# A change to a kernel

A Trainium2 kernel in Tile. Each change is traced through the code before it is run; then its result is given, and at the end why.

## The inputs

From the reference program:

~~~python
kernel_name = 'mk_adj_preln_d2_adj_512_5e125e'
~~~

The reference program's inputs, by name, type and shape:

~~~text
x: float32 [128, 128, 512]
adj: float32 [128, 128, 128]
L0_gnn_W1: float32 [1024, 512]
L0_gnn_b1: float32 [1024]
L0_gnn_gamma: float32 [1024]
L0_gnn_beta: float32 [1024]
L0_gnn_W2: float32 [512, 1024]
L0_gnn_b2: float32 [512]
L1_gnn_W: float32 [512, 1024]
~~~

## The kernel

This version passes the check below.

~~~python
from contextlib import ExitStack
import concourse.bass as bass
import concourse.tile as tile
from concourse import mybir
from concourse._compat import with_exitstack
FP = mybir.dt.float32
AF = mybir.ActivationFunctionType
ALU = mybir.AluOpType
AX = mybir.AxisListType
PSUM = bass.MemoryType.PSUM
DRAM = bass.MemoryType.DRAM
EPS_LN = 1e-5
EPS_DEG = 1e-6
TINY = 1.1754943508222875e-38
@with_exitstack
def gnn_kernel(
    ctx: ExitStack,
    tc: tile.TileContext,
    x: bass.AP,
    adj: bass.AP,
    w1t: bass.AP,
    b1: bass.AP,
    gamma: bass.AP,
    beta: bass.AP,
    w2t: bass.AP,
    b2: bass.AP,
    wt: bass.AP,
    out: bass.AP,
):
    nc = tc.nc
    N, C, D = x.shape
    DH = w1t.shape[1]
    P = 128
    B = 32
    Q = P // B
    KD, KH = D // P, DH // P
    NP = N // 2
    assert C == P and D == 512 and DH == 2 * D and N % 2 == 0
    ADD, SUB, MUL, MAX = ALU.add, ALU.subtract, ALU.mult, ALU.max
    const = ctx.enter_context(tc.tile_pool(name="const", bufs=1))
    pool = ctx.enter_context(tc.tile_pool(name="pool", bufs=2))
    dram = ctx.enter_context(tc.tile_pool(name="dram", bufs=3, space=DRAM))
    psum = ctx.enter_context(tc.tile_pool(name="psum", bufs=6, space=PSUM))
    def bank(name):
        return psum.tile([P, 512], FP, tag="w", name=name)
    def small_bank(name):
        return psum.tile([P, 512], FP, tag="n", name=name, bufs=2)
    X, ADJ, ADJB = {}, {}, {}
    def load_blocks(dst, src):
        for j in range(Q):
            nc.sync.dma_start(
                out=dst[B * j : B * (j + 1)].rearrange("b g (i a) -> b g i a", a=B),
                in_=src.rearrange("g (i b) (j a) -> j b g i a", b=B, a=B)[j],
            )
    def load(p):
        pair = slice(2 * p, 2 * p + 2)
        X[p] = pool.tile([P, 2, D], FP, tag="x", name="x_t", bufs=4)
        ADJB[p] = pool.tile([P, 2, P], FP, tag="adjb", name="adjb")
        ADJ[p] = pool.tile([P, 2, P], FP, tag="adj", name="adj_t")
        nc.sync.dma_start(out=X[p], in_=x[pair].rearrange("g c d -> c g d"))
        load_blocks(ADJB[p], adj[pair])
        nc.sync.dma_start(out=ADJ[p], in_=adj[pair].rearrange("g c e -> c g e"))
    b1_bc = const.tile([P, DH], FP, name="b1_bc")
    b2_bc = const.tile([P, D], FP, name="b2_bc")
    gb = const.tile([P, 2, KH], FP, name="gb")
    eps = const.tile([P, 1], FP, name="eps")
    nc.vector.memset(eps, EPS_LN)
    def operands(tag, k, n):
        return {m: const.tile([P, k, n], FP, name=tag + m)
                for m in ("b11", "b21", "b22", "t1", "t2", "t3", "t4")}
    w1, w2, w3 = operands("w1", 2, 512), operands("w2", 4, 256), operands("w3", 2, 512)
    BLOCKS = (("b11", 0, 0), ("b21", 1, 0), ("t3", 0, 1), ("b22", 1, 1))
    def load_w1():
        for m, rows, cols in BLOCKS:
            nc.scalar.dma_start(
                out=w1[m],
                in_=w1t[256 * rows : 256 * rows + 256, 512 * cols : 512 * cols + 512]
                .rearrange("(k p) h -> p k h", p=P))
    def load_small():
        for jj in range(Q):
            for i, v in enumerate((beta, gamma)):
                nc.sync.dma_start(
                    out=gb[B * jj : B * (jj + 1), i].rearrange("a (l h) -> a l h", h=2),
                    in_=v.rearrange("(l a) (j h) -> j a l h", a=B, j=Q)[jj])
        nc.sync.dma_start(out=b2_bc, in_=b2.partition_broadcast(P))
    def vector_of(i, k):
        c = 2 * (k % 4) + k // 4
        return gb[:, i, c : c + 1]
    def load_w2():
        for jj in range(Q):
            src = w2t.rearrange("(j k a) o -> j a k o", j=Q, a=B)[jj]
            for m, rows, cols in BLOCKS:
                nc.sync.dma_start(
                    out=w2[m][B * jj : B * (jj + 1)],
                    in_=src[:, 4 * rows : 4 * rows + 4, 256 * cols : 256 * cols + 256])
    def load_w3():
        for jj in range(Q):
            src = wt.rearrange("(n j k a) o -> j a n k o", n=2, j=Q, a=B)[jj]
            for m, rows, cols in BLOCKS:
                nc.gpsimd.dma_start(out=w3[m][B * jj : B * (jj + 1)],
                                    in_=src[:, cols, 2 * rows : 2 * rows + 2, :])
    def weight_sums(w, eng):
        eng.tensor_tensor(w["t1"], w["t3"], w["b11"], SUB)
        nc.gpsimd.tensor_tensor(w["t3"], w["b22"], w["t3"], SUB)
        eng.tensor_tensor(w["t2"], w["b22"], w["t1"], SUB)
        eng.tensor_tensor(w["t4"], w["b21"], w["t2"], SUB)
    c0 = const.tile([P, D], FP, name="c0")
    def beta_products():
        pc = bank("pc")
        for k in range(KH):
            betas = pool.tile([P, P], FP, tag="betas", name="betas")
            nc.vector.tensor_copy(betas, vector_of(0, k).to_broadcast([P, P]))
            for cols, ms in enumerate((("b11", "b21"), ("t3", "b22"))):
                nc.tensor.matmul(pc[:, 256 * cols : 256 * cols + 256], betas,
                                 w2[ms[k // 4]][:, k % 4, :], start=(k == 0 and cols == 0),
                                 stop=(k == KH - 1), skip_group_check=True)
        nc.vector.tensor_copy(c0, pc)
    def scale_w2(m, rows):
        for k in range(4):
            nc.scalar.activation(w2[m][:, k, :], w2[m][:, k, :], AF.Copy,
                                 scale=vector_of(1, 4 * rows + k))
    def ln_stats(src, mv, tag):
        width = src.shape[-1]
        st = pool.tile([P, width // 512, 6], FP, tag=tag + "st", name="st")
        for i in range(width // 512):
            nc.vector.bn_stats(st[:, i, :], src[:, i * 512 : (i + 1) * 512])
        nc.vector.bn_aggr(mv, st.rearrange("p i s -> p (i s)"))
    def ln_scale(mv, tag):
        sd = pool.tile([P, 2], FP, tag=tag + "sd", name="sd")
        nc.scalar.activation(sd, mv[:, :, 1], AF.Sqrt, bias=eps)
        rs = pool.tile([P, 2, 2], FP, tag=tag + "rs", name="rs")
        nc.vector.reciprocal(rs[:, 0, :], sd)
        nc.vector.scalar_tensor_tensor(rs[:, 1, :], mv[:, :, 0], -1.0, rs[:, 0, :], MUL, MUL)
        return rs
    def seven(w, left, kk, n, hooks, fill):
        A, Bb, Cc = bank("pA"), bank("pB"), bank("pC")
        A, Bb, Cc = A[:, :n], Bb[:, :n], Cc[:, :n]
        def product(dst, lhs, rhs, first):
            for k in range(kk):
                nc.tensor.matmul(dst, left[lhs](k), w[rhs][:, k, :], start=(first and k == 0),
                                 stop=(k == kk - 1), skip_group_check=True)
        for name, dst, lhs, rhs, first in (
            ("p1", A, "a11", "b11", True),
            ("p2", Bb, "a12", "b21", True),
            ("p6", A, "s2", "t2", False),
            ("p5", Cc, "s1", "t1", True),
            ("p7", A, "s3", "t3", False),
            ("fill", None, None, None, None),
            ("p4", A, "a22", "t4", False),
            ("p3", Cc, "s4", "b22", False),
        ):
            if dst is None:
                for f in fill:
                    f()
            else:
                product(dst, lhs, rhs, first)
            if hooks["bg"]:
                for f in hooks["bg"].pop(0):
                    f()
            if name in hooks:
                hooks[name](A, Bb, Cc)
    MV, RS = {}, {}
    HT, ANT, SB, S, DN = ({} for _ in range(5))
    H0, L1, R, NT, L2, G, X1, H3, H3T, L3, GB, OP, PZ, PS = ({} for _ in range(14))
    def stats(p, kind, g):
        if (kind, p) not in MV:
            MV[kind, p] = pool.tile([P, 2, 2], FP, tag=f"mv{kind}", name="mv")
        src = R[p][g] if kind == 2 else (X if kind == 1 else X1)[p][:, g, :]
        ln_stats(src, MV[kind, p][:, g, :], f"l{kind}")
    def scales(p, kind):
        RS[kind, p] = ln_scale(MV.pop((kind, p)), f"l{kind}")
    def prep_adj(p):
        a = ADJ.pop(p)
        deg = pool.tile([P, 2], FP, tag="deg", name="deg")
        nc.vector.tensor_reduce(deg, a, AX.X, ADD)
        nc.vector.tensor_scalar(deg, deg, EPS_DEG, None, MAX)
        nc.vector.reciprocal(deg, deg)
        nc.vector.tensor_tensor(a, a, deg.unsqueeze(2).to_broadcast([P, 2, P]), MUL)
        d = dram.tile([2, P, P], FP, tag="and", name="an_scratch")
        nc.sync.dma_start(out=d.rearrange("g c e -> c g e"), in_=a)
        anb = pool.tile([P, 2, P], FP, tag="anb", name="anb", bufs=1)
        load_blocks(anb, d)
        ANT[p] = anb
    def prep_incidence(p, part):
        if part == 0:
            at = pool.tile([P, 2, P], FP, tag="ht", name="adjt", bufs=1)
            nc.vector.transpose(at.rearrange("p g c -> p (g c)"),
                                ADJB.pop(p).rearrange("p g c -> p (g c)"))
            SB[p] = pool.tile([P, 2, P + 1], FP, tag="sb", name="sb", bufs=1)
            nc.vector.tensor_copy(SB[p][:, :, P : P + 1], at[:, :, 0:1])
            nc.vector.tensor_scalar(at, at, 0.0, None, ALU.not_equal)
            HT[p] = at
            return
        cnt = pool.tile([P, 2], FP, tag="cnt", name="cnt")
        nc.vector.tensor_reduce(cnt, HT[p], AX.X, ADD)
        nc.vector.tensor_scalar(cnt, cnt, 1.0, None, MAX)
        nc.vector.reciprocal(cnt, cnt)
        nc.vector.tensor_tensor(SB[p][:, :, :P], HT[p], cnt.unsqueeze(2).to_broadcast([P, 2, P]), MUL)
    def prep_norm(p, g):
        rs = RS[1, p]
        if p not in H0:
            H0[p] = pool.tile([P, 2, D], FP, tag="h0", name="h0", bufs=1)
        nc.scalar.activation(H0[p][:, g, :], X[p][:, g, :], AF.Relu,
                             bias=rs[:, 1, g : g + 1], scale=rs[:, 0, g : g + 1])
    def residual(p, g):
        nc.gpsimd.tensor_tensor(X[p][:, g, :], X[p][:, g, :], H0[p][:, g, :], ADD)
        nc.gpsimd.tensor_tensor(X[p][:, g, :], X[p][:, g, :], b2_bc, ADD)
    def prep_ant(p):
        anb = ANT[p]
        ANT[p] = pool.tile([P, 2, P], FP, tag="ant", name="ant", bufs=4)
        nc.vector.transpose(ANT[p].rearrange("p g c -> p (g c)"), anb.rearrange("p g c -> p (g c)"))
    def node_matrix(p):
        ps = small_bank("ps_s")
        sb, ht = SB.pop(p), HT.pop(p)
        for g in range(2):
            nc.tensor.matmul(ps[:, g * 256 : g * 256 + P + 1], ht[:, g, :], sb[:, g, :],
                             start=True, stop=True)
        v = ps.rearrange("p (g c) -> p g c", g=2)
        S[p] = pool.tile([P, 2, P], FP, tag="s", name="s", bufs=3)
        nc.scalar.activation(S[p], v[:, :, :P], AF.Copy)
        inv = pool.tile([P, 2], FP, tag="inv", name="inv")
        nc.vector.tensor_scalar(inv, v[:, :, P], TINY, None, MAX)
        nc.vector.reciprocal(inv, inv)
        DN[p] = pool.tile([P, 2], FP, tag="dinv", name="dinv", bufs=4)
        nc.vector.scalar_tensor_tensor(DN[p], v[:, :, P], 0.0, inv, ALU.is_gt, MUL)
    def left_tiles(tag, names, k):
        return {m: pool.tile([P, k, P], FP, tag=tag + m, name=tag + m, bufs=1) for m in names}
    def chunked(tiles):
        return {m: (lambda k, t=t: t[:, k, :]) for m, t in tiles.items()}
    def conv1_nodes(p):
        h = H0[p]
        pz = []
        for g in range(2):
            z = small_bank("pz")
            for k in range(KD):
                nc.tensor.matmul(z[:, k * P : (k + 1) * P], h[:, g, k * P : (k + 1) * P],
                                 S[p][:, g, :], start=True, stop=True)
            pz.append(z.rearrange("p (k c) -> p k c", k=KD))
        PZ[p] = pz
    def conv1_left(p):
        pz = PZ.pop(p)
        l = left_tiles("z", ("a11", "a12", "a22", "s1", "s2", "s3", "s4"), 2)
        nc.scalar.activation(l["a11"], pz[0][:, :2], AF.Copy)
        nc.scalar.activation(l["a22"], pz[1][:, 2:], AF.Copy)
        nc.scalar.activation(l["a12"], pz[0][:, 2:], AF.Copy)
        nc.vector.tensor_tensor(l["s1"], pz[1][:, :2], l["a22"], ADD)
        nc.vector.tensor_tensor(l["s3"], l["a11"], pz[1][:, :2], SUB)
        nc.gpsimd.tensor_tensor(l["s2"], l["s1"], l["a11"], SUB)
        nc.gpsimd.tensor_tensor(l["s4"], l["a12"], l["s2"], SUB)
        L1[p] = chunked(l)
    def conv1_weights(p, bg, fill):
        dn = DN[p]
        ra, rb = (pool.tile([P, DH], FP, tag="r", name="r", bufs=3) for _ in range(2))
        R[p] = [ra, rb]
        lo, hi = slice(0, 512), slice(512, 1024)
        da, db = dn[:, 0:1], dn[:, 1:2]
        stt = nc.vector.scalar_tensor_tensor
        def p7(A, Bb, Cc):
            nc.scalar.activation(rb[:, hi], A, AF.Copy, scale=db)
            stt(rb[:, hi], Cc, db, rb[:, hi], MUL, ADD)
            nc.gpsimd.tensor_tensor(rb[:, hi], rb[:, hi], b1_bc[:, hi], ADD)
        def p3(A, Bb, Cc):
            stt(ra[:, hi], Cc, da, ra[:, hi], MUL, ADD)
            for h in (lo, hi):
                nc.gpsimd.tensor_tensor(ra[:, h], ra[:, h], b1_bc[:, h], ADD)
        seven(w1, L1.pop(p), 2, 512, {
            "bg": bg,
            "p1": lambda A, Bb, Cc: nc.scalar.activation(ra[:, lo], A, AF.Copy, scale=da),
            "p2": lambda A, Bb, Cc: stt(ra[:, lo], Bb, da, ra[:, lo], MUL, ADD),
            "p6": lambda A, Bb, Cc: nc.scalar.activation(ra[:, hi], A, AF.Copy, scale=da),
            "p7": p7,
            "p4": lambda A, Bb, Cc: stt(rb[:, lo], A, db, b1_bc[:, lo], MUL, ADD),
            "p3": p3,
        }, fill)
    def inner_relu(p, g):
        nc.scalar.activation(R[p][g], R[p][g], AF.Relu)
    def inner_norm(p, g):
        rs = RS[2, p]
        nc.scalar.activation(R[p][g], R[p][g], AF.Identity, bias=rs[:, 1, g : g + 1],
                             scale=rs[:, 0, g : g + 1])
    def inner_transpose(p, g):
        t = pool.tile([P, Q, B, KH], FP, tag="bt", name="bt", bufs=1)
        nc.vector.transpose(t.rearrange("p j b k -> p j k b"),
                            R[p][g].rearrange("p (j k b) -> p j k b", j=Q, k=KH))
        d = dram.tile([P, DH], FP, tag="nd", name="n_scratch")
        nc.sync.dma_start(out=d, in_=t.rearrange("p j b k -> p (j b k)"))
        nt = pool.tile([P, P, KH], FP, tag="nt", name="nt")
        for jj in range(Q):
            nc.sync.dma_start(
                out=nt[B * jj : B * (jj + 1)].rearrange("a (i b) k -> a i (b k)", b=B),
                in_=d.rearrange("(i a) (j e) -> j a i e", a=B, j=Q)[jj])
        NT[p, g] = nt
    def conv2_left(p, *names):
        if p not in L2:
            L2[p] = {m: pool.tile([P, 4, P], FP, tag="n" + m, name="n" + m, bufs=1)
                     for m in ("a11", "a12", "a22", "s1", "s2", "s3", "s4")}
        l = L2[p]
        na, nb = (NT[p, g].rearrange("p c k -> p k c") if (p, g) in NT else None for g in range(2))
        tt, copy = nc.vector.tensor_tensor, nc.scalar.activation
        for m in names:
            if m == "a11":
                copy(l[m], na[:, :4], AF.Copy)
            elif m == "a12":
                copy(l[m], na[:, 4:], AF.Copy)
            elif m == "a22":
                copy(l[m], nb[:, 4:], AF.Copy)
            elif m == "s1":
                tt(l[m], nb[:, :4], nb[:, 4:], ADD)
            elif m == "s2":
                tt(l[m], l["s1"], l["a11"], SUB)
            elif m == "s3":
                tt(l[m], na[:, :4], nb[:, :4], SUB)
            elif m == "s4":
                nc.gpsimd.tensor_tensor(l[m], l["a12"], l["s2"], SUB)
    def conv2_weights(p, bg, fill):
        G[p] = g = pool.tile([P, 2, D], FP, tag="g", name="g", bufs=1)
        lo, hi = slice(0, 256), slice(256, 512)
        tt, copy = nc.vector.tensor_tensor, nc.scalar.activation
        def p7(A, Bb, Cc):
            copy(g[:, 1, hi], A, AF.Copy)
            tt(g[:, 1, hi], Cc, g[:, 1, hi], ADD)
            nc.gpsimd.tensor_tensor(g[:, 1, hi], g[:, 1, hi], c0[:, hi], ADD)
        def p3(A, Bb, Cc):
            tt(g[:, 0, hi], Cc, g[:, 0, hi], ADD)
            nc.gpsimd.tensor_tensor(g[:, 0, :], g[:, 0, :], c0, ADD)
        seven(w2, chunked(L2.pop(p)), 4, 256, {
            "bg": bg,
            "p1": lambda A, Bb, Cc: copy(g[:, 0, lo], A, AF.Copy),
            "p2": lambda A, Bb, Cc: tt(g[:, 0, lo], Bb, g[:, 0, lo], ADD),
            "p6": lambda A, Bb, Cc: copy(g[:, 0, hi], A, AF.Copy),
            "p7": p7,
            "p4": lambda A, Bb, Cc: tt(g[:, 1, lo], A, c0[:, lo], ADD),
            "p3": p3,
        }, fill)
    def conv2_nodes(p):
        g, s = G.pop(p), S.pop(p)
        for i in (1, 0):
            py = small_bank("py")
            nc.tensor.matmul(py, s[:, i, :], g[:, i, :], start=True, stop=True)
            PS[p, i] = py
    def conv2_out(p, g):
        if p not in X1:
            X1[p] = pool.tile([P, 2, D], FP, tag="x1", name="x1")
        nc.vector.scalar_tensor_tensor(X1[p][:, g, :], PS.pop((p, g)), DN[p][:, g : g + 1],
                                       X[p][:, g, :], MUL, ADD)
    def layer1_norm(p, g):
        rs = RS[3, p]
        if p not in H3:
            H3[p] = pool.tile([P, 2, D], FP, tag="h3", name="h3", bufs=1)
        nc.scalar.activation(H3[p][:, g, :], X1[p][:, g, :], AF.Relu,
                             bias=rs[:, 1, g : g + 1], scale=rs[:, 0, g : g + 1])
    def layer1_transpose(p, g):
        t = pool.tile([P, Q, B, KD], FP, tag="hbt", name="hbt")
        nc.vector.transpose(t.rearrange("p j b k -> p j k b"),
                            H3[p][:, g, :].rearrange("p (j k b) -> p j k b", j=Q, k=KD))
        d = dram.tile([P, D], FP, tag="hd", name="h_scratch")
        nc.sync.dma_start(out=d, in_=t.rearrange("p j b k -> p (j b k)"))
        if p not in H3T:
            H3T[p] = pool.tile([P, 2, P, KD], FP, tag="h3t", name="h3t", bufs=1)
        for jj in range(Q):
            nc.sync.dma_start(
                out=H3T[p][B * jj : B * (jj + 1), g].rearrange("a (i b) k -> a i (b k)", b=B),
                in_=d.rearrange("(i a) (j e) -> j a i e", a=B, j=Q)[jj])
    def layer1_left(p):
        t = H3T.pop(p)
        na, nb = (t[:, g].rearrange("p c k -> p k c") for g in range(2))
        l = left_tiles("h", ("s1", "s2", "s3", "s4"), 2)
        nc.vector.tensor_tensor(l["s1"], nb[:, :2], nb[:, 2:], ADD)
        nc.vector.tensor_tensor(l["s3"], na[:, :2], nb[:, :2], SUB)
        nc.gpsimd.tensor_tensor(l["s2"], l["s1"], na[:, :2], SUB)
        nc.gpsimd.tensor_tensor(l["s4"], na[:, 2:], l["s2"], SUB)
        L3[p] = chunked(l) | {
            "a11": lambda k: t[:, 0, :, k],
            "a12": lambda k: t[:, 0, :, 2 + k],
            "a22": lambda k: t[:, 1, :, 2 + k],
        }
    def layer1_weights(p, bg, fill):
        GB[p] = gb_t = pool.tile([P, 2, D], FP, tag="gb", name="gb_t", bufs=1)
        o = pool.tile([P, D], FP, tag="oa", name="oa", bufs=1)
        tt, copy = nc.vector.tensor_tensor, nc.scalar.activation
        def p7(A, Bb, Cc):
            copy(gb_t[:, 1, :], A, AF.Copy)
            tt(gb_t[:, 1, :], Cc, gb_t[:, 1, :], ADD)
        def p3(A, Bb, Cc):
            tt(gb_t[:, 0, :], Cc, gb_t[:, 0, :], ADD)
            OP[p] = A, Bb, o
        seven(w3, L3.pop(p), 2, 512, {
            "bg": bg,
            "p1": lambda A, Bb, Cc: copy(o, A, AF.Copy),
            "p6": lambda A, Bb, Cc: copy(gb_t[:, 0, :], A, AF.Copy),
            "p7": p7,
            "p3": p3,
        }, fill)
    def aggregate(p):
        A, Bb, o = OP[p]
        g, an = GB.pop(p), ANT.pop(p)
        nc.tensor.matmul(A, an[:, 1, :], g[:, 1, :], start=False, stop=True, skip_group_check=True)
        nc.tensor.matmul(Bb, an[:, 0, :], g[:, 0, :], start=False, stop=True, skip_group_check=True)
    def finish(p):
        A, Bb, o = OP.pop(p)
        x1 = X1[p]
        nc.vector.scalar_tensor_tensor(x1[:, 1, :], A, 0.0, x1[:, 1, :], MAX, ADD)
        nc.vector.tensor_tensor(o, Bb, o, ADD)
        nc.vector.scalar_tensor_tensor(x1[:, 0, :], o, 0.0, x1[:, 0, :], MAX, ADD)
        nc.sync.dma_start(out=out[2 * p : 2 * p + 2].rearrange("g c d -> c g d"), in_=x1)
    def at(p, f, *a):
        return [lambda: f(p, *a)] if 0 <= p < NP else []
    def run(stage, p, bg, fill):
        if 0 <= p < NP:
            stage(p, bg, fill)
            return
        for i, fs in enumerate(bg):
            for f in (fill if i == 5 else []) + fs:
                f()
    def first(t):
        run(conv1_weights, t, [
            at(t + 2, load) + at(t - 2, stats, 3, 1) + at(t - 1, conv2_left, "a11")
            + at(t - 2, stats, 3, 0),
            at(t - 2, scales, 3) + at(t - 1, conv2_left, "a12", "s3"),
            at(t - 2, layer1_norm, 1) + at(t - 1, conv2_left, "s2", "s4"),
            at(t - 2, layer1_norm, 0) + at(t - 2, layer1_transpose, 1),
            at(t - 2, layer1_transpose, 0),
            [],
            at(t - 3, finish),
            at(t - 1, conv2_left, "a22") + at(t + 1, prep_ant),
        ], at(t - 3, aggregate) + at(t + 1, node_matrix))
    def second(t, adj_of=None):
        run(conv2_weights, t - 1, [
            at(t, inner_relu, 1) + at(t + 2 if adj_of is None else adj_of, prep_adj),
            at(t, stats, 2, 1),
            at(t, inner_relu, 0) + at(t - 2, layer1_left),
            at(t + 1, prep_norm, 0) + at(t, stats, 2, 0),
            at(t, scales, 2) + at(t + 1, prep_norm, 1),
            at(t, inner_norm, 1) + at(t + 2, prep_incidence, 0),
            at(t + 1, conv1_left),
            at(t, inner_norm, 0) + at(t, inner_transpose, 1),
        ], at(t + 1, conv1_nodes))
    def third(t):
        run(layer1_weights, t - 2, [
            at(t + 2, prep_incidence, 1) + at(t + 1, residual, 1),
            at(t, inner_transpose, 0) + at(t + 1, residual, 0),
            at(t + 2, stats, 1, 0),
            at(t + 2, stats, 1, 1),
            at(t + 2, scales, 1),
            [],
            at(t - 1, conv2_out, 1) + at(t - 1, conv2_out, 0),
            at(t, conv2_left, "s1"),
        ], at(t - 1, conv2_nodes))
    def head():
        load_w1()
        load(0)
        nc.sync.dma_start(out=b1_bc, in_=b1.partition_broadcast(P))
        load(1)
        load_w2()
        load_small()
        for g in range(2):
            stats(0, 1, g)
        scales(0, 1)
        prep_incidence(0, 0)
        prep_incidence(0, 1)
        for g in range(2):
            prep_norm(0, g)
        node_matrix(0)
        conv1_nodes(0)
        weight_sums(w1, nc.vector)
        conv1_left(0)
        conv1_weights(0, [
            at(0, residual, 1) + at(0, residual, 0) + at(1, prep_incidence, 0),
            at(1, prep_incidence, 1),
            at(1, stats, 1, 0),
            at(1, stats, 1, 1) + at(1, scales, 1),
            at(0, prep_adj) + at(2, load),
            at(1, prep_norm, 1),
            at(1, prep_norm, 0),
            [],
        ], at(1, node_matrix))
        conv1_nodes(1)
        conv1_left(1)
        inner_relu(0, 1)
        stats(0, 2, 1)
        inner_relu(0, 0)
        stats(0, 2, 0)
        scales(0, 2)
        beta_products()
        for g in (1, 0):
            inner_norm(0, g)
            inner_transpose(0, g)
        conv1_weights(1, [
            [lambda: scale_w2("b11", 0)] + at(0, prep_ant),
            at(2, prep_incidence, 0) + at(2, prep_incidence, 1) + at(1, prep_adj) + at(3, load),
            [lambda: scale_w2("t3", 0)] + at(2, stats, 1, 0),
            at(2, stats, 1, 1) + at(2, scales, 1),
            [lambda: scale_w2("b22", 1)] + at(1, residual, 1) + at(1, residual, 0),
            [lambda: scale_w2("b21", 1)],
            [lambda: weight_sums(w2, nc.vector)],
            at(1, prep_ant),
        ], at(2, node_matrix))
        conv2_left(0, "a11", "a12", "s1", "s3", "s2", "s4", "a22")
        second(1, 2)
        load_w3()
        weight_sums(w3, nc.gpsimd)
        prep_ant(2)
        prep_adj(3)
        third(1)
    def tail(t):
        p = t - 1
        conv2_nodes(p)
        run(layer1_weights, t - 2, [
            [],
            at(p, conv2_out, 1) + at(p, conv2_out, 0) + at(p, stats, 3, 1) + at(p, stats, 3, 0),
            at(p, scales, 3),
            at(p, layer1_norm, 1) + at(p, layer1_norm, 0),
            at(p, layer1_transpose, 1) + at(p, layer1_transpose, 0),
            [],
            [],
            [],
        ], [])
        aggregate(t - 2)
        layer1_left(p)
        finish(t - 2)
        layer1_weights(p, [[]] * 8, [])
        aggregate(p)
        finish(p)
    with tc.manual_schedule():
        head()
        for t in range(2, NP):
            first(t)
            second(t)
            third(t)
        first(NP)
        second(NP)
        tail(NP)
_OUT = ((128, 128, 512), "float32")
def kernel(x, adj, L0_gnn_W1, L0_gnn_b1, L0_gnn_gamma, L0_gnn_beta, L0_gnn_W2, L0_gnn_b2, L1_gnn_W):
    import numpy as np
    import concourse.bacc as bacc
    from concourse.bass_utils import run_bass_kernel_spmd
    given = {
        "x": np.asarray(x),
        "adj": np.asarray(adj),
        "w1t": np.asarray(L0_gnn_W1).T,
        "b1": np.asarray(L0_gnn_b1),
        "gamma": np.asarray(L0_gnn_gamma).reshape(-1, 128).T,
        "beta": np.asarray(L0_gnn_beta).reshape(-1, 128).T,
        "w2t": np.asarray(L0_gnn_W2).T,
        "b2": np.asarray(L0_gnn_b2),
        "wt": np.asarray(L1_gnn_W).T,
    }
    nc = bacc.Bacc("TRN2", target_bir_lowering=False, num_devices=1)
    arrays, args = {}, []
    for name, a in given.items():
        a = np.ascontiguousarray(a)
        arrays[f"in_{name}_dram"] = a
        args.append(nc.dram_tensor(f"in_{name}_dram", a.shape, mybir.dt.from_np(a.dtype), kind="ExternalInput").ap())
    shape, dtype = _OUT
    args.append(nc.dram_tensor("out_dram", shape, mybir.dt.from_np(np.dtype(dtype)), kind="ExternalOutput").ap())
    with tile.TileContext(nc) as tc:
        gnn_kernel(tc, *args)
    r = run_bass_kernel_spmd(nc, [arrays], core_ids=[0])
    return r.results[0]["out_dram"]
~~~

## The check

Each version is built for the chip and then run in the instruction-level simulator with its race detector on. The run must end, and the outputs must be finite and agree with the reference within bounds. A version can fail by a data race, a semaphore race, a deadlock, NaN or inf, wrong values, a read of memory that it has not written, or a refusal by the build. The simulator fills memory that was never written with NaN and refuses most reads of bytes that still belong to an earlier tile. Tile gives a tile its slot at its first write; tiles of one tag take their slots in the order in which the code first writes them, while other ready work may be reordered; a deadlock over slots is found when the kernel is built.

## Change 1, to the kernel above

~~~diff
--- before.py
+++ after.py
@@ -46,19 +46,19 @@
     def small_bank(name):
         return psum.tile([P, 512], FP, tag="n", name=name, bufs=2)
     X, ADJ, ADJB = {}, {}, {}
-    def load_blocks(dst, src):
+    def load_blocks(dst, src, queue=nc.sync):
         for j in range(Q):
-            nc.sync.dma_start(
+            queue.dma_start(
                 out=dst[B * j : B * (j + 1)].rearrange("b g (i a) -> b g i a", a=B),
                 in_=src.rearrange("g (i b) (j a) -> j b g i a", b=B, a=B)[j],
             )
-    def load(p):
+    def load(p, queue=nc.sync):
         pair = slice(2 * p, 2 * p + 2)
         X[p] = pool.tile([P, 2, D], FP, tag="x", name="x_t", bufs=4)
         ADJB[p] = pool.tile([P, 2, P], FP, tag="adjb", name="adjb")
         ADJ[p] = pool.tile([P, 2, P], FP, tag="adj", name="adj_t")
         nc.sync.dma_start(out=X[p], in_=x[pair].rearrange("g c d -> c g d"))
-        load_blocks(ADJB[p], adj[pair])
+        load_blocks(ADJB[p], adj[pair], queue)
         nc.sync.dma_start(out=ADJ[p], in_=adj[pair].rearrange("g c e -> c g e"))
     b1_bc = const.tile([P, DH], FP, name="b1_bc")
     b2_bc = const.tile([P, D], FP, name="b2_bc")
@@ -82,7 +82,6 @@
                 nc.sync.dma_start(
                     out=gb[B * jj : B * (jj + 1), i].rearrange("a (l h) -> a l h", h=2),
                     in_=v.rearrange("(l a) (j h) -> j a l h", a=B, j=Q)[jj])
-        nc.sync.dma_start(out=b2_bc, in_=b2.partition_broadcast(P))
     def vector_of(i, k):
         c = 2 * (k % 4) + k // 4
         return gb[:, i, c : c + 1]
@@ -105,16 +104,20 @@
         eng.tensor_tensor(w["t2"], w["b22"], w["t1"], SUB)
         eng.tensor_tensor(w["t4"], w["b21"], w["t2"], SUB)
     c0 = const.tile([P, D], FP, name="c0")
+    BC = {}
+    def spread_beta():
+        BC[0] = pool.tile([P, KH, P], FP, tag="nt", name="betas")
+        for k in range(KH):
+            nc.vector.tensor_copy(BC[0][:, k, :], vector_of(0, k).to_broadcast([P, P]))
     def beta_products():
-        pc = bank("pc")
+        BC[1] = pc = bank("pc")
         for k in range(KH):
-            betas = pool.tile([P, P], FP, tag="betas", name="betas")
-            nc.vector.tensor_copy(betas, vector_of(0, k).to_broadcast([P, P]))
             for cols, ms in enumerate((("b11", "b21"), ("t3", "b22"))):
-                nc.tensor.matmul(pc[:, 256 * cols : 256 * cols + 256], betas,
+                nc.tensor.matmul(pc[:, 256 * cols : 256 * cols + 256], BC[0][:, k, :],
                                  w2[ms[k // 4]][:, k % 4, :], start=(k == 0 and cols == 0),
                                  stop=(k == KH - 1), skip_group_check=True)
-        nc.vector.tensor_copy(c0, pc)
+    def beta_rows():
+        nc.vector.tensor_copy(c0, BC[1])
     def scale_w2(m, rows):
         for k in range(4):
             nc.scalar.activation(w2[m][:, k, :], w2[m][:, k, :], AF.Copy,
@@ -161,6 +164,7 @@
                 hooks[name](A, Bb, Cc)
     MV, RS = {}, {}
     HT, ANT, SB, S, DN = ({} for _ in range(5))
+    HB = {}
     H0, L1, R, NT, L2, G, X1, H3, H3T, L3, GB, OP, PZ, PS = ({} for _ in range(14))
     def stats(p, kind, g):
         if (kind, p) not in MV:
@@ -349,18 +353,20 @@
             H3[p] = pool.tile([P, 2, D], FP, tag="h3", name="h3", bufs=1)
         nc.scalar.activation(H3[p][:, g, :], X1[p][:, g, :], AF.Relu,
                              bias=rs[:, 1, g : g + 1], scale=rs[:, 0, g : g + 1])
-    def layer1_transpose(p, g):
-        t = pool.tile([P, Q, B, KD], FP, tag="hbt", name="hbt")
-        nc.vector.transpose(t.rearrange("p j b k -> p j k b"),
+    def layer1_blocks(p, g):
+        if p not in HB:
+            HB[p] = pool.tile([P, 2, Q, B, KD], FP, tag="hbt", name="hbt", bufs=1)
+        nc.vector.transpose(HB[p][:, g].rearrange("p j b k -> p j k b"),
                             H3[p][:, g, :].rearrange("p (j k b) -> p j k b", j=Q, k=KD))
-        d = dram.tile([P, D], FP, tag="hd", name="h_scratch")
-        nc.sync.dma_start(out=d, in_=t.rearrange("p j b k -> p (j b k)"))
-        if p not in H3T:
-            H3T[p] = pool.tile([P, 2, P, KD], FP, tag="h3t", name="h3t", bufs=1)
+    def layer1_transpose(p):
+        d = dram.tile([2, P, D], FP, tag="hd", name="h_scratch")
+        nc.sync.dma_start(out=d.rearrange("g c e -> c g e"),
+                          in_=HB.pop(p).rearrange("p g j b k -> p g (j b k)"))
+        H3T[p] = t = pool.tile([P, 2, P, KD], FP, tag="h3t", name="h3t", bufs=1)
         for jj in range(Q):
             nc.sync.dma_start(
-                out=H3T[p][B * jj : B * (jj + 1), g].rearrange("a (i b) k -> a i (b k)", b=B),
-                in_=d.rearrange("(i a) (j e) -> j a i e", a=B, j=Q)[jj])
+                out=t[B * jj : B * (jj + 1)].rearrange("a g (i b) k -> a (g i) (b k)", b=B),
+                in_=d.rearrange("g (i a) (j e) -> j a (g i) e", a=B, j=Q)[jj])
     def layer1_left(p):
         t = H3T.pop(p)
         na, nb = (t[:, g].rearrange("p c k -> p k c") for g in range(2))
@@ -394,15 +400,20 @@
     def aggregate(p):
         A, Bb, o = OP[p]
         g, an = GB.pop(p), ANT.pop(p)
+        nc.tensor.matmul(Bb, an[:, 0, :], g[:, 0, :], start=False, stop=True, skip_group_check=True)
         nc.tensor.matmul(A, an[:, 1, :], g[:, 1, :], start=False, stop=True, skip_group_check=True)
-        nc.tensor.matmul(Bb, an[:, 0, :], g[:, 0, :], start=False, stop=True, skip_group_check=True)
     def finish(p):
         A, Bb, o = OP.pop(p)
         x1 = X1[p]
-        nc.vector.scalar_tensor_tensor(x1[:, 1, :], A, 0.0, x1[:, 1, :], MAX, ADD)
         nc.vector.tensor_tensor(o, Bb, o, ADD)
         nc.vector.scalar_tensor_tensor(x1[:, 0, :], o, 0.0, x1[:, 0, :], MAX, ADD)
-        nc.sync.dma_start(out=out[2 * p : 2 * p + 2].rearrange("g c d -> c g d"), in_=x1)
+        if p == NP - 1:
+            nc.sync.dma_start(out=out[2 * p], in_=x1[:, 0, :])
+        nc.vector.scalar_tensor_tensor(x1[:, 1, :], A, 0.0, x1[:, 1, :], MAX, ADD)
+        if p == NP - 1:
+            nc.sync.dma_start(out=out[2 * p + 1], in_=x1[:, 1, :])
+        else:
+            nc.sync.dma_start(out=out[2 * p : 2 * p + 2].rearrange("g c d -> c g d"), in_=x1)
     def at(p, f, *a):
         return [lambda: f(p, *a)] if 0 <= p < NP else []
     def run(stage, p, bg, fill):
@@ -413,28 +424,33 @@
             for f in (fill if i == 5 else []) + fs:
                 f()
     def first(t):
+        left = [at(t - 1, conv2_left, *m) for m in (("a11",), ("a12", "s3"), ("s2", "s4"), ("a22",))]
+        if t == 2:
+            left = [[]] * 3 + [at(t - 1, conv2_left, "a11", "a12", "s1", "s3", "s2", "s4", "a22")]
         run(conv1_weights, t, [
-            at(t + 2, load) + at(t - 2, stats, 3, 1) + at(t - 1, conv2_left, "a11")
-            + at(t - 2, stats, 3, 0),
-            at(t - 2, scales, 3) + at(t - 1, conv2_left, "a12", "s3"),
-            at(t - 2, layer1_norm, 1) + at(t - 1, conv2_left, "s2", "s4"),
-            at(t - 2, layer1_norm, 0) + at(t - 2, layer1_transpose, 1),
-            at(t - 2, layer1_transpose, 0),
+            at(t + 2, load) + at(t - 2, stats, 3, 1) + left[0] + at(t - 2, stats, 3, 0),
+            at(t - 2, scales, 3) + left[1],
+            at(t - 2, layer1_norm, 1) + left[2],
+            at(t - 2, layer1_norm, 0) + at(t - 2, layer1_blocks, 1),
+            at(t - 2, layer1_blocks, 0) + at(t - 2, layer1_transpose),
             [],
             at(t - 3, finish),
-            at(t - 1, conv2_left, "a22") + at(t + 1, prep_ant),
+            left[3] + at(t + 1, prep_ant),
         ], at(t - 3, aggregate) + at(t + 1, node_matrix))
-    def second(t, adj_of=None):
+    def second(t):
+        late = t == NP
         run(conv2_weights, t - 1, [
-            at(t, inner_relu, 1) + at(t + 2 if adj_of is None else adj_of, prep_adj),
+            at(t, inner_relu, 1) + at(t + 2, prep_adj),
             at(t, stats, 2, 1),
-            at(t, inner_relu, 0) + at(t - 2, layer1_left),
+            at(t, inner_relu, 0) + ([] if late else at(t - 2, layer1_left)),
             at(t + 1, prep_norm, 0) + at(t, stats, 2, 0),
             at(t, scales, 2) + at(t + 1, prep_norm, 1),
             at(t, inner_norm, 1) + at(t + 2, prep_incidence, 0),
             at(t + 1, conv1_left),
             at(t, inner_norm, 0) + at(t, inner_transpose, 1),
         ], at(t + 1, conv1_nodes))
+        if late:
+            layer1_left(t - 2)
     def third(t):
         run(layer1_weights, t - 2, [
             at(t + 2, prep_incidence, 1) + at(t + 1, residual, 1),
@@ -447,16 +463,17 @@
             at(t, conv2_left, "s1"),
         ], at(t - 1, conv2_nodes))
     def head():
+        load(0, nc.scalar)
         load_w1()
-        load(0)
-        nc.sync.dma_start(out=b1_bc, in_=b1.partition_broadcast(P))
+        for dst, src in ((b1_bc, b1), (b2_bc, b2)):
+            nc.sync.dma_start(out=dst, in_=src.partition_broadcast(P))
         load(1)
+        load_small()
         load_w2()
-        load_small()
         for g in range(2):
             stats(0, 1, g)
+        prep_incidence(0, 0)
         scales(0, 1)
-        prep_incidence(0, 0)
         prep_incidence(0, 1)
         for g in range(2):
             prep_norm(0, g)
@@ -470,55 +487,73 @@
             at(1, stats, 1, 0),
             at(1, stats, 1, 1) + at(1, scales, 1),
             at(0, prep_adj) + at(2, load),
+            at(1, prep_norm, 0),
             at(1, prep_norm, 1),
-            at(1, prep_norm, 0),
-            [],
+            [spread_beta],
         ], at(1, node_matrix))
         conv1_nodes(1)
+        inner_relu(0, 1)
         conv1_left(1)
-        inner_relu(0, 1)
         stats(0, 2, 1)
         inner_relu(0, 0)
         stats(0, 2, 0)
         scales(0, 2)
         beta_products()
+        inner_norm(0, 1)
+        inner_transpose(0, 1)
+        inner_norm(0, 0)
+        prep_incidence(2, 0)
+        prep_incidence(2, 1)
+        inner_transpose(0, 0)
+        conv1_weights(1, [
+            [lambda: scale_w2("b11", 0)] + at(0, prep_ant) + at(1, residual, 1) + at(1, residual, 0),
+            [lambda: scale_w2("b21", 1)],
+            [lambda: scale_w2("t3", 0)] + at(1, prep_adj) + at(3, load),
+            at(2, stats, 1, 0) + at(2, stats, 1, 1),
+            [lambda: scale_w2("b22", 1), beta_rows] + at(2, scales, 1),
+            at(2, prep_norm, 0) + at(2, prep_norm, 1),
+            [lambda: weight_sums(w2, nc.vector)],
+            at(1, prep_ant) + [load_w3],
+        ], at(2, node_matrix))
+        conv1_nodes(2)
+        conv2_left(0, "a11", "a12", "s1", "s3", "s2", "s4", "a22")
+        conv2_weights(0, [
+            at(1, inner_relu, 1) + at(2, prep_adj),
+            at(1, stats, 2, 1),
+            at(1, inner_relu, 0),
+            at(1, stats, 2, 0),
+            at(1, scales, 2),
+            at(1, inner_norm, 1) + at(3, prep_incidence, 0),
+            at(2, conv1_left),
+            at(1, inner_norm, 0) + at(1, inner_transpose, 1),
+        ], [])
+        weight_sums(w3, nc.gpsimd)
+        conv2_nodes(0)
+        prep_incidence(3, 1)
+        inner_transpose(1, 0)
         for g in (1, 0):
-            inner_norm(0, g)
-            inner_transpose(0, g)
-        conv1_weights(1, [
-            [lambda: scale_w2("b11", 0)] + at(0, prep_ant),
-            at(2, prep_incidence, 0) + at(2, prep_incidence, 1) + at(1, prep_adj) + at(3, load),
-            [lambda: scale_w2("t3", 0)] + at(2, stats, 1, 0),
-            at(2, stats, 1, 1) + at(2, scales, 1),
-            [lambda: scale_w2("b22", 1)] + at(1, residual, 1) + at(1, residual, 0),
-            [lambda: scale_w2("b21", 1)],
-            [lambda: weight_sums(w2, nc.vector)],
-            at(1, prep_ant),
-        ], at(2, node_matrix))
-        conv2_left(0, "a11", "a12", "s1", "s3", "s2", "s4", "a22")
-        second(1, 2)
-        load_w3()
-        weight_sums(w3, nc.gpsimd)
+            residual(2, g)
+            conv2_out(0, g)
+            stats(3, 1, g)
+        scales(3, 1)
         prep_ant(2)
         prep_adj(3)
-        third(1)
     def tail(t):
         p = t - 1
         conv2_nodes(p)
         run(layer1_weights, t - 2, [
             [],
             at(p, conv2_out, 1) + at(p, conv2_out, 0) + at(p, stats, 3, 1) + at(p, stats, 3, 0),
-            at(p, scales, 3),
-            at(p, layer1_norm, 1) + at(p, layer1_norm, 0),
-            at(p, layer1_transpose, 1) + at(p, layer1_transpose, 0),
+            at(p, scales, 3) + at(p, layer1_norm, 1) + at(p, layer1_norm, 0)
+            + at(p, layer1_blocks, 1) + at(p, layer1_blocks, 0) + at(p, layer1_transpose),
+            [],
+            [],
             [],
             [],
             [],
         ], [])
-        aggregate(t - 2)
         layer1_left(p)
-        finish(t - 2)
-        layer1_weights(p, [[]] * 8, [])
+        layer1_weights(p, [[]] * 5 + [[], at(t - 2, finish), []], at(t - 2, aggregate))
         aggregate(p)
         finish(p)
     with tc.manual_schedule():
~~~

### Trace

1. The hunks, in the diff's order.
 - `load_blocks` and `load` gain a `queue`, and `load(0, nc.scalar)` uses it for ADJB.
 - The `b2_bc` load moves from `load_small` to `head`.
 - The betas go into one `[P, KH, P]` tile of tag "nt". `pc` (tag "w") is held until `beta_rows`, which writes `c0`.
 - `layer1_blocks` writes one `[P, 2, Q, B, KD]` tile, tag "hbt", bufs=1. `layer1_transpose` stores both graphs to a `[2, P, D]` DRAM tile and loads H3T in four DMAs.
 - `aggregate` and `finish` swap graph order, and the last output goes out in two DMAs.
 - `first` moves all of `conv2_left(1)` to slot 7 for t=2. `second` delays `layer1_left` for t=NP.
 - `head` is reordered, with `conv2_weights(0, ...)` written out and `third(1)` expanded.
 - `tail` moves `layer1_transpose(p)` to slot 2. It also moves `aggregate(t - 2)` and `finish(t - 2)` inside `layer1_weights(p)`.

2. Queue change. The `nc.scalar` DMAs write ADJB[0] (first slot, fresh). `prep_incidence(0, 0)` reads it through a tracked tile. `b2_bc` is loaded in `head` before `residual(0, 1)`. Closed by `for dst, src in ((b1_bc, b1), (b2_bc, b2))`.

3. Betas in "nt". The size is 8*128*4 = 4096 bytes, the same as `[P, P, KH]`, and "nt" has two slots. First writes run: betas (slot 0), nt(0,1) (slot 1), nt(0,0) (slot 0 again). The third needs the `beta_products` matmuls finished, and they are issued before `inner_transpose(0, 1)`. nt(1,1) needs `conv2_left(0, ...)`, which stands before `conv2_weights(0, ...)`. nt(1,0) needs the same reads. `gb` is filled by `load_small()` before `spread_beta`. This closes.

4. Does holding `pc` exhaust the six "w" banks? conv1(0) takes 1-3, `pc` takes 4, and conv1(1) takes 5, 6 and a freed one. `beta_rows` in slot 4 of conv1(1) frees bank 4 before conv2(0) needs it. The unscaled W2 is read by matmuls issued before `scale_w2("b11", 0)`, and all four blocks are scaled before slot 6's `weight_sums(w2, nc.vector)`. `c0` is first read in conv2(0)'s p7 hook, after `beta_rows`. This closes.

5. Head reordering.
 - "n" has two banks. node_matrix(2) takes one and evacuates it. conv1_nodes(2) takes two, which `conv1_left(2)` reads in slot 6 of conv2(0). `conv2_nodes(0)` follows, and conv2(0)'s fill is `[]`.
 - H0 is single: `prep_norm(2, ...)` in slot 5 needs `conv1_nodes(1)` and `residual(1, ...)` (slot 0), both earlier.
 - "ht" and "sb" are single: `prep_incidence(2, 0)` follows node_matrix(1), and `prep_incidence(3, 0)` follows node_matrix(2).
 - "adj" has two: prep_adj(1) directly precedes load(3), and prep_adj(2) precedes load(4).
 - "anb" is single: prep_ant(0), prep_adj(1), prep_ant(1), prep_adj(2), prep_ant(2), prep_adj(3) alternate.
 - "r" has three: the rb of pair 1 needs a slot of pair 0, and R[0][1] and R[0][0] are last read by `inner_transpose(0, 1)` and `inner_transpose(0, 0)`, both before conv1(1).
 All of these close.

6. conv2_left(1) at t=2. The removed `third(1)` had computed "s1". The new list carries "s1" before "s2" and runs before `second(2)` pops L2[1]. For t=3, `third(2)` still computes "s1" for pair 2. This closes.

7. Merged transpose indices. In H3T the g step is 512 elements and the i step is 32*4 = 128 with count 4, so (g i) is a single step of 128 with count 8. In DRAM the g step is 65536 and the i step is 16384 with count 4, so it merges too. Both sides are [32, 8, 128], in the same order. Partitions come only from dim a on the SBUF side. HB costs 4096 bytes in one slot, where two slots of 2048 stood. Values close.

8. Tail, H3T. H3T[NP-1] is first written in slot 2 of layer1_weights(NP-2), while p4 of that stage still reads `t[:, 1, :, 2 + k]` of H3T[NP-2]. Only the sync queue waits for p4. p4 needs nothing that sits behind that wait, as its weights and left tiles are already made. The wait ends.

9. Tail, tag "oa". Lines: `o = pool.tile([P, D], FP, tag="oa", name="oa", bufs=1)` and `"p1": lambda A, Bb, Cc: copy(o, A, AF.Copy)`. The old o (pair NP-2) is read and written by `finish(NP-2)`. The new call is `layer1_weights(p, [[]] * 5 + [[], at(t - 2, finish), []], at(t - 2, aggregate))`. Seven products by hand for pair NP-1:
 - PE: p1 into A (start).
 - ACT: `copy(o_new, A)`. This is o_new's first write, and the only slot belongs to o_old until `finish(NP-2)` is done.
 - PE: p2 into Bb, then p6 into A with first=False. p6 changes the A that the ACT copy must read, so it waits for that copy.
 - PE, after p6: p5, p7, then fill = `aggregate(NP-2)`.
 - DVE: `finish(NP-2)` in slot 6, whose first line `tensor_tensor(o, Bb, o, ADD)` reads the Bb completed by `aggregate(NP-2)`.
 The cycle is: ACT copy → finish(NP-2) → aggregate(NP-2) → (PE order) p6 → ACT copy. Does any second slot break it? The diff leaves `layer1_weights` alone, so bufs=1 stands.

10. Same place, tag "gb". `gb_t` has bufs=1 too. Its first write is `copy(gb_t[:, 0, :], A, AF.Copy)` in the p6 hook, and the old GB is read by `aggregate(NP-2)` in the later fill. p7 accumulates into A and must wait for that copy, and aggregate stands behind p7. This is a second, independent cycle.

11. Could the order on PE save it? The Trainium skill's tensor engine page says that matmuls start and complete in program order and that only weight loads are pulled ahead, so the chip gives no escape. The remaining escape is at build, by moving aggregate and finish before p6. The whole body stands under `with tc.manual_schedule():`, which by its name keeps the written order; its inner working is not printed. Steady state has no such cycle: `aggregate(t - 3)` and `finish(t - 3)` sit in `first(t)`, ahead of `third(t)`. The earlier tail also put both before `layer1_weights(p, ...)`.

12. The rest of the tail. In the final `finish` each graph's output is stored after its own vector write, so that part is sound. "w" holds A and Bb of NP-2 plus three new banks, five of six.

13. Weighing. Data, indices, PSUM banks and the head's slot turnover all hold. The tail asks for the single "oa" slot in the p1 hook, and for the single "gb" slot in the p6 hook, before the work that frees them. That work lies behind matmuls that wait on those hooks. In written order the cycle is certain, and slot allocation should report it when the kernel is built. Forecast: deadlock.

Verdict before the run: it deadlocks (chance of passing: 6 in 100).

### Result

The version deadlocked.

~~~text
DeadlockException: Deadlock detected!
Tile oa_17825 (needed by I-17831, InstActivation from kernel.py::395) is waiting for a slot of tag 'oa' (without tag= or offset=, a tile's tag is its name) of pool 'pool' (bufs=1); all of that tag's slots are held by oa_17765.
If the tiles on a line above must be live at the same time, raise bufs= for their tag or give some of them another tag.
  line 592, in kernel: with tile.TileContext(nc) as tc:
~~~

## Trying a fix

Step 9 found it: in the last pair's p1 hook, the I-17831 activation needs oa_17825 while oa_17765 holds tag 'oa' (bufs=1). Step 10's "gb" cycle needs the same cure. The last pair needs other slots; idle "nt" offers two, whereas raising both counts would cost 6144 bytes.

~~~diff
--- before.py
+++ after.py
@@ -382,6 +382,8 @@
         }
     def layer1_weights(p, bg, fill):
-        GB[p] = gb_t = pool.tile([P, 2, D], FP, tag="gb", name="gb_t", bufs=1)
-        o = pool.tile([P, D], FP, tag="oa", name="oa", bufs=1)
+        last = p == NP - 1
+        bufs = 2 if last else 1
+        GB[p] = gb_t = pool.tile([P, 2, D], FP, tag="nt" if last else "gb", name="gb_t", bufs=bufs)
+        o = pool.tile([P, D], FP, tag="nt" if last else "oa", name="oa", bufs=bufs)
         tt, copy = nc.vector.tensor_tensor, nc.scalar.activation
         def p7(A, Bb, Cc):
~~~

Both NT tiles of the last pair are last read in `first(NP)`, so its `o` and `gb_t` get the two "nt" slots of 4096 bytes without waiting for `aggregate(t - 2)` or `finish(t - 2)`. SBUF does not grow: the tiles sum to about 211200 of about 212800 bytes, too tight for 6144 more. New PSUM use is nil. The remaining risk is a fault in head or tail that the deadlock hid. Chance of passing: 88 in 100.

The patched version passed the check.

The pass confirms that the last pair's `o` and `gb_t` fit in "nt" and that the head and tail hold no further fault for the check; it was not run on a chip. The patch cures the fault and keeps `aggregate(t - 2)` and `finish(t - 2)` inside the last stage, so it gives up nothing of the change. Issuing both before that stage would also mend it, at the cost of that overlap. The "gb" half was not tested alone.

## Why change 1 failed

The deciding rule is that, for a one-slot tag, the old tile's last use must not stand behind anything that waits for the new tile's first write. It comes from the code and the message. Before the change, the same `bufs=1` lines were protected by the order: `aggregate(t - 2)` and `finish(t - 2)` were issued before the last `layer1_weights(p, [[]] * 8, [])`.

On a chip. The build stops while the instructions are being ordered, so no program exists and nothing reaches a chip.

The trace in hindsight. Step 9 decided it, and it holds. Step 10's second cycle, over the single "gb" slot, is not shown by the message; the patched version does not have it, since the last pair's `gb_t` takes a slot of "nt", and that cycle alone was not run. Step 11 took the kept order from the name `manual_schedule`, whose working is not printed; the result agrees with it. The pass of the patched version supports the closings in steps 2 to 8 and the output order in step 12, as it keeps those changes. It also exercises step 12's count of five "w" banks, since `finish(t - 2)` still runs inside `layer1_weights(p, ...)`.

To carry over. When a consumer of one pair is moved inside the next pair's stage, list every tag that stage writes whose slots older tiles may still all hold (here the `bufs=1` tags "oa" and "gb"), and check that the old tile's last use is issued before the new tile's first write, or at least that it does not stand behind that write or behind any instruction that waits on it. If it does, restore the order or give the new tile a slot that is already free.
